# A change to a kernel

A Trainium2 kernel in raw Bass. Each change is traced through the code before it is run; then its result is given, and at the end why.

## The inputs

The reference program's inputs, by name, type and shape:

~~~text
x: float32 [16, 64, 256]
ctx_2048: float32 [16, 64, 256]
mask_BxS2_bk0: bool [16, 64]
L0_attn_Wq: float32 [256, 256]
L0_attn_Wk: float32 [256, 256]
L0_attn_Wv: float32 [256, 256]
L0_attn_Wo: float32 [256, 256]
L0_ffn_w_router: float32 [8, 256]
L0_ffn_wg: float32 [8, 640, 256]
L0_ffn_wu: float32 [8, 640, 256]
L0_ffn_wd: float32 [8, 256, 640]
L0_ffn_sg: float32 [2, 640, 256]
L0_ffn_su: float32 [2, 640, 256]
L0_ffn_sd: float32 [2, 256, 640]
L1_attn_Wq: float32 [256, 256]
L1_attn_Wk: float32 [256, 64]
L1_attn_Wv: float32 [256, 64]
L1_attn_Wo: float32 [256, 256]
L1_attn_lam: float32 [16]
L1_ffn_router_w: float32 [16, 256]
L1_ffn_expert_bias: float32 [16]
L1_ffn_gate_proj: float32 [16, 256, 224]
L1_ffn_up_proj: float32 [16, 256, 224]
L1_ffn_down_proj: float32 [16, 224, 256]
~~~

## The kernel

This version passes the check below. Parts that the changes do not touch are left out, as marked.

~~~python
from contextlib import ExitStack
import numpy as np
import concourse.bass as bass
from concourse import mybir
F32 = mybir.dt.float32
F32R = mybir.dt.float32r
BF16 = mybir.dt.bfloat16
U8 = mybir.dt.uint8
ALU = mybir.AluOpType
ACT = mybir.ActivationFunctionType
AX = mybir.AxisListType.X
P = 128
BATCH, SEQ, D = 16, 64, 256
TOKENS = BATCH * SEQ
TILES = TOKENS // P
# ... lines 16 to 21 left out
JP = 2
EPS = 1e-5
NEG = -1e30
XH = 8
GT = P // XH
SB, G4 = 4, 4
E0, SHARED0, I0, TOP0 = 8, 2, 640, 2
E1, I1, TOP1 = 16, 224, 4
# ... lines 30 to 33 left out
FIXED1 = E1
MORE1 = (TOKENS * TOP1 - E1) // P
BLOCKS1 = FIXED1 + MORE1
# ... lines 37 to 39 left out
W1 = C * 2 * I1 + 2 * D
W_SLOTS1 = 4
FAR = 16384.0
K_ID, K_COS, K_SIN0, K_SIN1, K_H16, K_B8, K_CAUSAL, K_TRI0, K_TRI1, K_ONE4, K_COS1, K_TOK, K_REG, K_PAD = (
    0, 128, 144, 160, 176, 184, 192, 256, 320, 576, 580, 596, 604, 620)
K_ALL = 621
# ... lines 46 to 55 left out
        self.eng, self.sem, self.per_round = eng, sem, per_round
    def start(self, i, n=0):
        self.base, self.n = i * self.per_round, n
    def done(self, ins):
        ins.then_inc(self.sem, 1)
        self.n += 1
# ... lines 62 to 70 left out
def decoder_kernel(nc, x, consts, routing, w_attn0, ctx_rows, ctx_cols, ctx_lhs, mask, w_shared0, w_routed0, w_attn1, lam, bias1, w_ffn1,
                   out, ctx_dram, rows0_dram, y0_dram, rows1_dram, y1_dram):
    with ExitStack() as whole:
        X = whole.enter_context(nc.sbuf_tensor("X", [P, TILES, D], F32))
        K = whole.enter_context(nc.sbuf_tensor("K", [P, K_ALL], F32))
        KR = whole.enter_context(nc.sbuf_tensor("KR", [P, R_ALL], F32))
        ps = whole.enter_context(nc.psum_tensor("ps", [P, 8, 512], F32))
        with nc.sbuf_tensor("XN", [P, TILES, D], F32) as XN, \
                nc.sbuf_tensor("xh", [P, C, TOKENS], F32R) as xh, \
                nc.sbuf_tensor("xl", [P, C, TOKENS], F32R) as xl, \
                nc.sbuf_tensor("dest0", [P, TOP0, TILES], mybir.dt.int32) as dest0, \
                nc.sbuf_tensor("wk0", [P, TOP0, TILES], F32) as wk0, \
                nc.sbuf_tensor("eb0", [P, BLOCKS0], mybir.dt.int32) as eb0:
            attention0(nc, x, consts, routing, w_attn0, ctx_rows, ctx_cols, mask, X, XN, xh, xl, K, KR, ps, dest0, wk0, eb0, rows0_dram,
                       rows1_dram)
            routed_experts(nc, "f0", w_shared0, w_routed0, rows0_dram, y0_dram, X, XN, xh, xl, K, ps, dest0, wk0, eb0)
        eb1 = whole.enter_context(nc.sbuf_tensor("eb1", [P, MORE1], mybir.dt.int32))
        rb1 = whole.enter_context(nc.sbuf_tensor("rb1", [P, MORE1], mybir.dt.int32))
        own1 = whole.enter_context(nc.sbuf_tensor("own1", [P, BLOCKS1, E1], F32))
        rw1 = [whole.enter_context(nc.sbuf_tensor(f"rw1{n}", [P, W1], F32)) for n in range(W_SLOTS1)]
        w1_loaded = [nc.alloc_semaphore(f"w1_loaded{n}") for n in range(W_SLOTS1)]
        attention1(nc, w_attn1, ctx_rows, ctx_lhs, lam, bias1, X, K, KR, ps, ctx_dram, rows1_dram, w_ffn1, rw1, w1_loaded, eb1, rb1, own1)
        sparse_experts(nc, "f1", w_ffn1, rows1_dram, y1_dram, X, K, KR, ps, rw1, w1_loaded, eb1, rb1, own1, out)
# ... lines 94 to 122 left out
def place_tokens(nc, dve, step, KR, tri, n_experts, top, n_blocks, sel, comb, prefix, count, more, nb, base, wide, dst, m, low,
                 destf, dest, wk, ebf, eb):
# ... lines 125 to 139 left out
    step.done(nc.vector.scalar_tensor_tensor(out=dst[:, :, :], in0=bc(base[:, :], 1, TILES), scalar=float(P), in1=prefix,
                                             op0=ALU.mult, op1=ALU.add))
    step.wait()
    nc.vector.scalar_tensor_tensor(out=m[:, :, :], in0=sel, scalar=-FAR, in1=dst[:, :, :], op0=ALU.mult, op1=ALU.add)
    after = wide[:, 0:n_blocks * E].rearrange("p (b e) -> p b e", e=E)
# ... lines 145 to 147 left out
    for k in range(top):
# ... lines 149 to 152 left out
        if k == 0:
            nc.vector.tensor_scalar(eb[:, :], ebf[:, :], float(E - 1), None, ALU.min)
# ... lines 155 to 158 left out
        step.done(nc.vector.scalar_tensor_tensor(out=m[:, :, :], in0=hit[:, :, :], scalar=2 * FAR, in1=m[:, :, :],
                                                 op0=ALU.mult, op1=ALU.add))
# ... lines 161 to 168 left out
def attention0(nc, x, consts, routing, w_attn, ctx_rows, ctx_cols, mask, X, XN, xh, xl, K, KR, ps, dest, wk, eb, rows_dram,
# ... lines 170 to 172 left out
    with ctx:
        def sb(name, shape, dt=F32):
            return ctx.enter_context(nc.sbuf_tensor("a_" + name, shape, dt))
        def slots(name, shape, dt=F32):
            return [sb(f"{name}{s}", shape, dt) for s in range(2)]
        def sem(name):
            semaphores.append(nc.alloc_semaphore("a_" + name))
            return semaphores[-1]
# ... lines 181 to 195 left out
        chosen = sb("chosen", [P, TILES * E0], BF16)
        upper = sb("upper", [P, P], BF16)
        ones = sb("ones", [P, P], BF16)
# ... lines 199 to 288 left out
        ident = K[:, K_ID:K_ID + P]
# ... lines 290 to 295 left out
        def _(sp):
            sp.dma_start(K[:], consts).then_inc(loaded, 16)
# ... lines 298 to 325 left out
        def _(pool):
# ... lines 327 to 330 left out
            nc.gpsimd.memset(ones[:], 1.0)
# ... lines 332 to 357 left out
        def _(dve):
# ... lines 359 to 366 left out
            nc.vector.tensor_copy(causal[:], K[:, K_CAUSAL:K_CAUSAL + SEQ])
# ... lines 368 to 381 left out
            def rope(i, s):
                dve.wait_ge(qk_ready, i * 2 + s + 1)
                q3 = bank(s, 1).rearrange("p (h d) -> p h d", d=HD)
                nc.vector.tensor_tensor(qk[s][:].rearrange("p (h d) -> p h d", d=HD), q3,
                                        bc(K[:, K_COS:K_COS + HD], 1, 2 * HEADS), ALU.mult)
                q4 = bank(s, 1).rearrange("p (h d e) -> p h d e", d=HD // 2, e=2)
                sin = bc(K[:, K_SIN0:K_SIN0 + HD], 1, 2 * HEADS).rearrange("p h (d e) -> p h d e", e=2)
# ... lines 389 to 392 left out
            def place_k(i, s):
                dve.wait_ge(kT_turned, i * 2 + s + 1)
                kT = bank(s, 1)[:, 0:2 * P].rearrange("p (c b k) -> p c b k", c=C, b=B2)
                for c in range(C):
                    ins = nc.vector.tensor_tensor(
                        Kbd[s][:, c].rearrange("p b (h k) -> p b h k", h=CH), bc(kT[:, c], 2, CH),
                        bc(bc(K[:, K_H16:K_H16 + CH], 1, B2), 3, SEQ), ALU.mult)
# ... lines 400 to 500 left out
            rank_and_combine(nc, dve, rstep, scores, K[:, K_TRI0:K_TRI0 + E0 * E0], E0, TOP0,
                             cmp, eq, rank, sums, comb)
            nc.vector.tensor_copy(chosen[:], rank[:]).then_inc(chosen_ready, 1)
# ... lines 504 to 506 left out
            place_tokens(nc, dve, pstep, KR, K[:, K_TRI0:K_TRI0 + E0 * E0], E0, TOP0, BLOCKS0,
                         rank[:].rearrange("p (t e) -> p t e", t=TILES), comb[:],
                         ps[:, 0, 0:TILES * E0].rearrange("p (t e) -> p t e", t=TILES), ps[:, 1, 0:E0],
                         more, nblk, base, wide, dst, room, low, destf, dest, wk, ebf, eb).then_inc(slots_ready, 1)
# ... lines 511 to 589 left out
        def _(pe):
# ... lines 591 to 715 left out
            nc.tensor.matmul(ps[:, 0, 0:TILES * E0], upper[:], chosen[:], start=True, stop=False, skip_group_check=True)
            for t in range(1, TILES):
                nc.tensor.matmul(ps[:, 0, t * E0:TILES * E0], ones[:], chosen[:, 0:(TILES - t) * E0], start=False,
                                 stop=(t == TILES - 1), skip_group_check=True)
            for t in range(TILES):
                mm = nc.tensor.matmul(ps[:, 1, 0:E0], ones[:], chosen[:, t * E0:(t + 1) * E0], start=(t == 0), stop=(t == TILES - 1))
            mm.then_inc(counted, 1)
    end_program(nc, semaphores)
def routed_experts(nc, tag, w_shared, w_routed, rows_dram, y_dram, X, XN, xh, xl, K, ps, dest, wk, eb):
# ... lines 725 to 728 left out
    W_SLOTS, H_SLOTS = 4, 4
    GU = 2 * C * P
    WC = GU + D
    R_SLOTS, X_SLOTS = 3, 6
# ... lines 733 to 736 left out
    RW = RD + I0 // P * D
    T_LAG, D_LAG = 2, 3
    with ctx:
        def sb(name, shape, dt=F32):
            return ctx.enter_context(nc.sbuf_tensor(f"{tag}_{name}", shape, dt))
        def sem(name):
            semaphores.append(nc.alloc_semaphore(f"{tag}_{name}"))
            return semaphores[-1]
        raw = [sb(f"raw{n}", [P, WC]) for n in range(W_SLOTS)]
        wh = [sb(f"wh{n}", [P, WC], F32R) for n in range(W_SLOTS)]
        wl = [sb(f"wl{n}", [P, WC], F32R) for n in range(W_SLOTS)]
# ... lines 748 to 753 left out
        rw = [sb(f"rw{n}", [P, RW]) for n in range(R_SLOTS)]
        xs = [sb(f"xs{n}", [P, D]) for n in range(X_SLOTS)]
# ... lines 756 to 761 left out
        w_loaded = [sem(f"w_loaded{n}") for n in range(W_SLOTS)]
# ... lines 763 to 771 left out
        down_done = sem("down_done")
# ... lines 773 to 776 left out
        scattered = sem("scattered")
        rw_loaded = [sem(f"rw_loaded{n}") for n in range(R_SLOTS)]
        xs_loaded = [sem(f"xs_loaded{n}") for n in range(X_SLOTS)]
# ... lines 780 to 792 left out
        ident = K[:, K_ID:K_ID + P]
        acc = [[ps[:, 4 + 2 * c + t, :] for t in range(HALVES)] for c in range(C)]
        @block.sync
        def _(sp):
            for j in range(SHARED_CHUNKS):
                if j >= W_SLOTS:
                    sp.wait_ge(wh_ready, j - W_SLOTS + 1)
                    sp.wait_ge(wl_ready, j - W_SLOTS + 1)
                sp.dma_start(raw[j % W_SLOTS][:], w_shared[j]).then_inc(w_loaded[j % W_SLOTS], 16)
            def load_weights(b):
                expert = sp.value_load(eb[0:1, b:b + 1], min_val=0, max_val=E0 - 1)
                if b >= R_SLOTS:
                    sp.wait_ge(r_down, PER * (b - R_SLOTS + 1))
                sp.dma_start(rw[b % R_SLOTS][:], w_routed[expert]).then_inc(rw_loaded[b % R_SLOTS], 16)
            def load_rows(b):
                if b >= X_SLOTS:
                    sp.wait_ge(x_turned, b - X_SLOTS + 1)
                sp.dma_start(xs[b % X_SLOTS][:], rows_dram[b * P:(b + 1) * P]).then_inc(xs_loaded[b % X_SLOTS], 16)
# ... lines 811 to 813 left out
            for b in range(R_SLOTS):
                load_weights(b)
            sp.wait_ge(scattered, 16 * TILES * TOP0)
            for b in range(X_SLOTS):
                load_rows(b)
            for b in range(BLOCKS0):
                if b + X_SLOTS < BLOCKS0:
                    load_rows(b + X_SLOTS)
                if b + R_SLOTS < BLOCKS0:
                    load_weights(b + R_SLOTS)
# ... lines 824 to 827 left out
        def _(pool):
            for t in range(TILES):
                for k in range(TOP0):
                    pool.indirect_dma_start(rows_dram, bass.IndirectOffsetOnAxis(ap=dest[:, k, t:t + 1], axis=0), XN[:, t, :], None
                                            ).then_inc(scattered, 16)
# ... lines 833 to 839 left out
        def _(act):
            def split(j):
                act.wait_ge(w_loaded[j % W_SLOTS], 16 * (j // W_SLOTS + 1))
                if j >= W_SLOTS:
                    act.wait_ge(down_done, (j - W_SLOTS + 1) * HALVES)
                nc.scalar.copy(wh[j % W_SLOTS][:], raw[j % W_SLOTS][:]).then_inc(wh_ready, 1)
            def high_h(u):
                act.wait_ge(h_ready, u + 1)
                if u >= H_SLOTS:
                    act.wait_ge(down_done, u - H_SLOTS + 1)
# ... lines 850 to 882 left out
        def _(dve):
            def split(j):
                dve.wait_ge(wh_ready, j + 1)
                nc.vector.tensor_tensor(wl[j % W_SLOTS][:], raw[j % W_SLOTS][:], wh[j % W_SLOTS][:].bitcast(F32),
# ... lines 887 to 941 left out
        def _(pe):
# ... lines 943 to 946 left out
            def gate_up(u):
                j, t = u // HALVES, u % HALVES
                w = j % W_SLOTS
# ... lines 950 to 961 left out
            def down(u):
                j, t = u // HALVES, u % HALVES
                w = j % W_SLOTS
# ... lines 965 to 970 left out
                mm.then_inc(down_done, 1)
# ... lines 972 to 985 left out
            def turn_x(b):
                pe.wait_ge(xs_loaded[b % X_SLOTS], 16 * (b // X_SLOTS + 1))
                if b >= 1:
                    pe.wait_ge(x_kept, b)
                for c in range(C):
                    mm = nc.tensor.transpose(ps[:, 6, c * P:(c + 1) * P], xs[b % X_SLOTS][:, c * P:(c + 1) * P], ident)
                mm.then_inc(x_turned, 1)
            def routed_gate_up(u):
# ... lines 994 to 1000 left out
                for c in range(C):
                    off = c * 2 * I0 + 2 * at
                    mm = nc.tensor.matmul(ps[:, u % 4, 0:2 * n], xT[b % 2][:, c, :], rw[b % R_SLOTS][:, off:off + 2 * n],
# ... lines 1004 to 1013 left out
            def routed_down(u):
# ... lines 1015 to 1019 left out
                for c in range(n // P):
                    off = RD + (at // P + c) * D
                    mm = nc.tensor.matmul(ps[:, 7, 0:D], rhT[u % 3][:, c, :], rw[b % R_SLOTS][:, off:off + D],
# ... lines 1023 to 1050 left out
def attention1(nc, w_attn, ctx_rows, ctx_lhs, lam, bias, X, K, KR, ps, ctx_dram, rows_dram, w_ffn, rw, w_loaded, eb, rb, own):
# ... lines 1052 to 1060 left out
    GROUPS = GT // GROUP
# ... lines 1062 to 1064 left out
    R_STEPS, D_STEPS, B_STEPS = 10, 2, 10
    SCORE_AT, EXP_AT, RELU_AT, PROBS_AT, WEIGH_AT = (1, 2), (3, 4), (8, 10), (11, 13), 14
    M_TURN = [0] + [5 * b - 1 for b in range(1, SB)]
    G_TURN = [g + 1 + (g + 1) // G4 - (g == GT - 1) for g in range(GT)]
    TURNS = GT + SB
    VS = 32
    assert sorted(M_TURN + G_TURN) == list(range(TURNS))
    with ctx:
        def sb(name, shape, dt=F32):
            return ctx.enter_context(nc.sbuf_tensor("b_" + name, shape, dt))
        def slots(name, shape, dt=F32):
            return [sb(f"{name}{s}", shape, dt) for s in range(2)]
        def sem(name):
            semaphores.append(nc.alloc_semaphore("b_" + name))
            return semaphores[-1]
# ... lines 1080 to 1097 left out
        hit = slots("hit", [P, TOP1, E1])
        slot_at = slots("slot_at", [P, E1])
        destf = slots("destf", [P, TOP1])
        dest = slots("dest", [P, TOP1], mybir.dt.int32)
        row = slots("row", [P, ROW1])
        chosen = sb("chosen", [P, TILES * E1], BF16)
        upper = sb("upper", [P, P], BF16)
        ones = sb("ones", [P, P], BF16)
        share = sb("share", [P, E1])
# ... lines 1107 to 1112 left out
        after = sb("after", [P, MORE1, E1])
# ... lines 1114 to 1142 left out
        vraw = slots("vraw", [P, C, GT * 8])
# ... lines 1144 to 1199 left out
        logits_ready = sem("logits_ready")
        logits_kept = sem("logits_kept")
        l_max = sem("l_max")
        l_exp = sem("l_exp")
        rank_step = sem("rank_step")
        chosen_ready = sem("chosen_ready")
        row_ready = sem("row_ready")
        hit_ready = sem("hit_ready")
        ones_set = sem("ones_set")
        prefixed = sem("prefixed")
        counted = sem("counted")
        slots_read = sem("slots_read")
        dest_step = sem("dest_step")
        dest_ready = sem("dest_ready")
        scattered = sem("scattered")
        block_step = sem("block_step")
        block = ctx.enter_context(nc.Block())
        ident = K[:, K_ID:K_ID + P]
        PAIR_LOOP = TILES // 2
        def four(i):
            return (i * 2 - 2, 0, i - 1), (i * 2 - 1, 1, i - 1), (i * 2, 0, i), (i * 2 + 1, 1, i)
        @block.sync
        def _(sp):
            sp.dma_start(W[:], w_attn).then_inc(loaded, 16)
            sp.dma_start(biast[:], bc(bias, 0, P)).then_inc(loaded, 16)
            for jj in range(2):
                sp.dma_start(lamt[jj * SEQ:(jj + 1) * SEQ], bc(lam[jj], 0, SEQ)).then_inc(loaded, 16)
            def load_v(t, s):
                sp.dma_start(vraw[s][:], ctx_lhs[t]).then_inc(ctx_loaded[s], 16)
# ... lines 1229 to 1239 left out
            sp.wait_ge(ctx_low, 1)
            sp.dma_start(ctx_dram[1].rearrange("t p d -> p t d"), clow[:].bitcast(F32)).then_inc(ctx_stored, 16)
            sp.wait_ge(ctx_stored, 32)
            sp.wait_ge(bufs_set, 3)
            for s in range(2):
                place_ctx(s, s)
            for i in range(1, PAIR_LOOP):
                for s in range(2):
                    sp.wait_ge(vt_ready, i * 2 + s - 1)
                    load_v(i * 2 + s, s)
                    sp.wait_ge(ret_ready, i * 2 + s - 1)
                    place_ctx(i * 2 + s, s)
            for n in range(W_SLOTS1):
                sp.dma_start(rw[n][:], w_ffn[n]).then_inc(w_loaded[n], 16)
            sp.wait_ge(scattered, 16 * TOP1 * TILES)
        @block.gpsimd
        def _(pool):
            step = Steps(pool, pool_step, POOL_STEPS)
            nc.gpsimd.memset(half[:], -0.5)
            nc.gpsimd.memset(ones[:], 1.0).then_inc(ones_set, 1)
            for s in range(2):
                nc.gpsimd.memset(Vbd[s][:], 0.0)
                nc.gpsimd.memset(VT[s][:], 0.0).then_inc(vt_cleared, 1)
                pool.wait_ge(vt_cleared, s + 1)
                for b in range(SB):
                    at = 16 * (b % 2) + 8
                    for c in range(C):
                        nc.gpsimd.memset(VT[s][:, c * SB + b, :, at:at + 8], 1.0)
            nc.gpsimd.memset(Cx[0][:].bitcast(F32), 0.0).then_inc(bufs_set, 1)
# ... lines 1269 to 1274 left out
            def differences(tile, b):
# ... lines 1276 to 1278 left out
                eb = e[s][:, u].rearrange("p u g h k -> p (u g h) k")
                step.done(nc.gpsimd.tensor_tensor(eb, eb, bc(w[s][:, u].rearrange("p u g h -> p (u g h)"), 2, SEQ), ALU.mult))
# ... lines 1281 to 1283 left out
                                        ALU.subtract).then_inc(diff_ready, 1)
            def normalise_diff(tile, b):
                t, s, _ = tile
                u = slice(b * JP, (b + 1) * JP)
                pool.wait_ge(relu_ready, t * B2 + b + 1)
                pool.wait_ge(dsum_ready, t * B2 + b + 1)
                db = d[s][:, u].rearrange("p u g k -> p (u g) k")
                nc.gpsimd.tensor_tensor(db, db, bc(dsum[s][:, b * JP * KV:(b + 1) * JP * KV], 2, SEQ), ALU.mult).then_inc(probs_ready, 1)
            def scatter(t):
                pool.wait_ge(row_ready, 2 * t + 2)
                pool.wait_ge(dest_ready, t + 1)
                for k in range(TOP1):
                    pool.indirect_dma_start(rows_dram.rearrange("b p d -> (b p) d"),
                                            bass.IndirectOffsetOnAxis(ap=dest[t % 2][:, k:k + 1], axis=0), row[t % 2][:], None
                                            ).then_inc(scattered, 16)
            def advance(a, c):
                if c is not None:
# ... lines 1301 to 1307 stand in the diff
                    for b in range(B2):
                        differences(a, b)
                    for b in range(B2):
                        normalise_diff(a, b)
                    step.end()
                    rsqrt(a, 1)
            advance((0, 0, 0), None)
            advance((1, 1, 0), None)
            for i in range(1, PAIR_LOOP):
                z, y, a, b = four(i)
# ... lines 1318 to 1323 stand in the diff
        def _(dve):
            a_steps = Steps(dve, a_step, A_STEPS)
            c_steps = Steps(dve, c_step, C_STEPS)
            r_steps = Steps(dve, rank_step, R_STEPS)
            d_steps = Steps(dve, dest_step, D_STEPS)
            b_steps = Steps(dve, block_step, B_STEPS)
            nc.vector.memset(Cx[1][:].bitcast(F32), 0.0).then_inc(c1_cleared, 1)
            nc.vector.tensor_copy(idb[:], ident).then_inc(set_up, 1)
            nc.vector.tensor_copy(upper[:], KR[:, R_UP:R_UP + P])
            nc.vector.tensor_copy(causal[:], K[:, K_CAUSAL:K_CAUSAL + SEQ]).then_inc(set_up, 1)
            nc.vector.tensor_copy(sel[:], bc(ident.rearrange("p (b r) -> p b r", b=SB), 2, 3)).then_inc(set_up, 1)
# ... lines 1335 to 1340 left out
            for s in range(2):
                for b in range(SB):
                    one = K[QROWS:KROWS, K_ONE4:K_ONE4 + G4]
                    ins = nc.vector.tensor_copy(Cx[s][QROWS:KROWS, b], bc(one, 2, D))
                ins.then_inc(bufs_set, 1)
            dve.wait_ge(loaded, 64)
            dve.wait_ge(ctx_high, 1)
            nc.vector.tensor_tensor(clow[:], craw[:], chigh[:].bitcast(F32), ALU.subtract).then_inc(ctx_low, 1)
            def normalise(steps, t, n, k):
                steps.done(nc.vector.bn_stats(stats[n][:], xt[n][:]))
                steps.wait()
                nc.vector.tensor_copy(seen[n][:], stats[n][:])
                steps.done(nc.vector.bn_aggr(mv[n][:], stats[n][:]))
                steps.wait()
                nc.vector.tensor_scalar(veps[n][:], mv[n][:, 1:2], EPS, None, ALU.add).then_inc(var_ready[k], 1)
            def apply_norm(t, n, k):
                dve.wait_ge(rstd_ready[k], t + 1)
                if k == 2 and t >= 2:
                    dve.wait_ge(scattered, 16 * TOP1 * (t - 1))
                to = row[t % 2][:, 0:D] if k == 2 else xn[n][:]
                nc.vector.tensor_scalar(to, xt[n][:], mv[n][:, 0:1], rstd[n][:], ALU.subtract, ALU.mult).then_inc(xn_ready[k], 1)
            def take(tile):
                t, s, _ = tile
                a_steps.start(t)
                a_steps.done(nc.vector.tensor_copy(xt[s][:], X[:, t, :]))
                a_steps.wait()
                normalise(a_steps, t, s, 0)
            def rope(tile):
                t, s, _ = tile
                dve.wait_ge(qk_ready, t + 1)
                src = ps[:, 1, 0:320]
                nc.vector.tensor_tensor(qk[s][:].rearrange("p (h d) -> p h d", d=HD), src.rearrange("p (h d) -> p h d", d=HD),
                                        bc(K[:, K_COS1:K_COS1 + HD], 1, HEADS + KV), ALU.mult)
                q4 = src.rearrange("p (h e d) -> p h e d", e=2, d=HD // 2)
                sin = bc(K[:, K_SIN1:K_SIN1 + HD], 1, HEADS + KV).rearrange("p h (e d) -> p h e d", e=2)
# ... lines 1376 to 1379 left out
            def place_k(tile):
                t, s, _ = tile
                dve.wait_ge(kT_turned, t + 1)
                nc.vector.tensor_tensor(Kbd[s][:], bc(ps[:, 1, 0:SEQ], 1, BLK), bc(K[:, K_B8:K_B8 + BLK], 2, SEQ),
# ... lines 1384 to 1448 left out
                c_steps.done(nc.vector.tensor_copy(X[:, t, :], xt[2][:]))
                c_steps.end()
            def place(t):
                s = t % 2
                d_steps.start(t)
                dve.wait_ge(slots_read, t + 1)
                dve.wait_ge(hit_ready, t + 1)
                d_steps.done(nc.vector.tensor_tensor(hit[s][:], hit[s][:], bc(slot_at[s][:], 1, TOP1), ALU.mult))
                d_steps.wait()
                d_steps.done(nc.vector.tensor_reduce(destf[s][:], hit[s][:], AX, ALU.add))
# ... lines 1459 to 1474 stand in the diff
                r_steps.start(t)
                dve.wait_ge(l_exp, t + 1)
                r_steps.done(nc.vector.reciprocal(lsum[s][:], lsum[s][:]))
                r_steps.wait()
                r_steps.done(nc.vector.tensor_scalar(probs[s][:], lexp[s][:], lsum[s][:], None, ALU.mult))
                r_steps.wait()
                other, mine = bc(probs[s][:], 1, E1), bc(probs[s][:], 2, E1)
                nc.vector.tensor_tensor(above[:], other, mine, ALU.is_gt)
                r_steps.done(nc.vector.tensor_tensor(equal[:], other, mine, ALU.is_equal))
                r_steps.wait()
            def count_above(tile):
                t, s, _ = tile
                tri = K[:, K_TRI1:K_TRI1 + E1 * E1].rearrange("p (e f) -> p e f", f=E1)
# ... lines 1488 to 1493 left out
            def pick(tile):
                t, s, _ = tile
                r_steps.done(nc.vector.tensor_scalar(picked[s][:], rank[s][:], float(TOP1) - 0.5, None, ALU.is_lt))
                r_steps.wait()
                nc.vector.tensor_copy(chosen[:, t * E1:(t + 1) * E1], picked[s][:]).then_inc(chosen_ready, 1)
# ... lines 1499 to 1501 left out
                nc.vector.tensor_tensor(hit[s][:], bc(rank[s][:], 1, TOP1), bc(KR[:, R_BLK:R_BLK + TOP1], 2, E1),
                                        ALU.is_equal).then_inc(hit_ready, 1)
                r_steps.wait()
                r_steps.done(nc.vector.reciprocal(total[s][:], total[s][:]))
                nc.vector.tensor_scalar(row[s][:, D + E1:ROW1], rank[s][:], float(TOKENS), K[:, K_TOK + t:K_TOK + t + 1],
                                        ALU.mult, ALU.add).then_inc(row_ready, 1)
                r_steps.wait()
                nc.vector.tensor_scalar(row[s][:, D:D + E1], kept[s][:], total[s][:], None, ALU.mult).then_inc(row_ready, 1)
                r_steps.end()
            def assign_blocks():
                b_steps.start(0)
# ... lines 1513 to 1519 stand in the diff
                b_steps.done(nc.vector.tensor_reduce(extra[:], big[:], AX, ALU.add))
                b_steps.wait()
                tri = K[:, K_TRI1:K_TRI1 + E1 * E1].rearrange("p (e f) -> p e f", f=E1)
                nc.vector.tensor_scalar(skip[:], extra[:], -1.0, float(REGION1), ALU.mult, ALU.add)
                b_steps.done(nc.vector.tensor_tensor(square[:], bc(extra[:], 1, E1), tri, ALU.mult))
                b_steps.wait()
                b_steps.done(nc.vector.tensor_reduce(ahead[:], square[:], AX, ALU.add))
                b_steps.wait()
                b_steps.done(nc.vector.tensor_tensor(upto[:], ahead[:], extra[:], ALU.add))
                b_steps.wait()
                b_steps.done(nc.vector.tensor_tensor(after[:], bc(upto[:], 1, MORE1), bc(KR[:, R_BLK:R_BLK + MORE1], 2, E1), ALU.is_le))
                b_steps.wait()
                nc.vector.tensor_reduce(ebf[:], after[:], AX, ALU.add)
                b_steps.done(nc.vector.tensor_tensor(past[:], after[:], bc(skip[:], 1, MORE1), ALU.mult))
                b_steps.wait()
                nc.vector.tensor_scalar(ebf[:], ebf[:], float(E1 - 1), None, ALU.min)
                b_steps.done(nc.vector.tensor_reduce(rbf[:], past[:], AX, ALU.add))
                b_steps.wait()
                nc.vector.tensor_copy(eb[:], ebf[:])
                b_steps.done(nc.vector.tensor_tensor(rbf[:], rbf[:], KR[:, R_BLK + 1:R_BLK + 1 + MORE1], ALU.add))
                b_steps.wait()
                nc.vector.tensor_scalar(rb[:], rbf[:], float(SPARE1), None, ALU.min)
                nc.vector.tensor_tensor(own[:, FIXED1:BLOCKS1], bc(ebf[:], 2, E1), bc(iota, 1, MORE1), ALU.is_equal)
                b_steps.end()
# ... lines 1544 to 1594 left out
                    keep_pT(a)
                if c is not None:
                    pick(c)
                if a is not None:
                    add_attention(a)
                    apply_norm(a[0], a[1], 1)
            advance((0, 0, 0), None, None)
            advance((1, 1, 0), (0, 0, 0), None)
            for i in range(1, PAIR_LOOP):
                z, y, a, b = four(i)
                advance(a, y, z)
# ... lines 1606 to 1615 stand in the diff
            def keep_xT(t, n, k, bank):
                act.wait_ge(xn_turned[k], t + 1)
                nc.scalar.copy(xT[n][:], ps[:, bank, 0:D].rearrange("p (c t) -> p c t", c=C)).then_inc(xT_ready[k], 1)
            def place_v(tile):
                t, s, _ = tile
                act.wait_ge(v_ready, t + 1)
                for h in range(2):
                    at = slice(h * SEQ, (h + 1) * SEQ)
                    src = ps[at, 2, 0:B2 * 2 * HD].rearrange("p (b g d) -> p b g d", b=B2, g=2)
                    ins = nc.scalar.copy(Vbd[s][at, :, :, h * HD:(h + 1) * HD], src)
                ins.then_inc(v_placed, 1)
# ... lines 1627 to 1630 left out
            def exps(tile, b):
                t, s, _ = tile
                act.wait_ge(shifted, t * UNITS + b + 3)
                eb = e[s][:, b * JP:(b + 1) * JP].rearrange("p u g h k -> p (u g h k)")
                nc.scalar.activation(eb, eb, ACT.Exp, scale=SC).then_inc(exp_ready, 1)
# ... lines 1636 to 1682 left out
            def advance(a, b, c):
# ... lines 1684 to 1702 left out
                if b is not None:
                    for g in range(GT):
                        if g % G4 == G4 - 1 and g < GT - 1:
# ... lines 1706 to 1740 left out
        def _(pe):
# ... lines 1742 to 1886 left out
            def count_in_front(t, at):
                pe.wait_ge(chosen_ready, t + 1)
                if t == 0:
                    pe.wait_ge(ones_set, 1)
                for n in range(t + 1):
                    mm = nc.tensor.matmul(at, upper[:] if n == t else ones[:], chosen[:, n * E1:(n + 1) * E1], start=(n == 0), stop=(n == t))
                mm.then_inc(prefixed, 1)
            def advance(a, b, c):
# ... lines 1895 to 1898 left out
                    keep_busy(14)
                    for n in range(2):
                        first_scores(b, n)
                    keep_busy(6)
                    for n in range(2, 2 * C):
                        first_scores(b, n)
                if a is not None:
                    turn_xn(a[0], a[1], 0, 0)
                if c is not None:
                    turn_xn(c[0], 2, 2, OUT)
# ... lines 1909 to 1915 stand in the diff
                if b is not None:
                    turn_max(b, 0)
                if a is not None and b is None:
                    turn_qk(a)
                    for j in range(JP):
                        score(a, j)
                    for n in range(B2):
                        turn_probs(a, n)
                    weigh_values(a)
                    project_out(a)
                if b is not None:
                    for g in range(GT):
                        block_of, j = g // G4, g % G4
                        if j == G4 - 1 and g < GT - 1:
                            turn_max(b, block_of + 1)
                        second_scores(b, g)
                        if j < 2 and block_of + 1 < SB:
                            for n in range(2):
# ... lines 1934 to 1940 stand in the diff
                        if a is not None:
                            if g == 0:
                                turn_qk(a)
                            for j, due in enumerate(SCORE_AT):
                                if g == due:
                                    score(a, j)
                            for n, due in enumerate(PROBS_AT):
                                if g == due:
# ... lines 1949 to 1954 stand in the diff
            pe.wait_ge(loaded, 64)
            pe.wait_ge(set_up, 4)
            advance((0, 0, 0), None, None)
            advance((1, 1, 0), (0, 0, 0), None)
            for i in range(1, PAIR_LOOP):
                z, y, a, b = four(i)
                advance(a, y, z)
                advance(b, a, y)
# ... lines 1963 to 1977 stand in the diff
        def sb(name, shape, dt=F32):
            return ctx.enter_context(nc.sbuf_tensor(f"{tag}_{name}", shape, dt))
# ... lines 1980 to 1985 stand in the diff
        h = [sb(f"h{n}", [P, HID]) for n in range(2)]
        hT = [sb(f"hT{n}", [P, 2, P]) for n in range(2)]
        aux = [sb(f"aux{n}", [P, 2, E1]) for n in range(2)]
        pick = [sb(f"pick{n}", [P, 2]) for n in range(A_SLOTS)]
        to = [sb(f"to{n}", [P, 1], mybir.dt.int32) for n in range(A_SLOTS)]
        ys = [sb(f"ys{n}", [P, D]) for n in range(Y_SLOTS)]
        nowhere = sb("nowhere", [P, BLOCKS1])
        yk = [sb(f"yk{t}", [P, TOP1, D]) for t in range(TILES)]
        xs_loaded = [sem(f"xs_loaded{n}") for n in range(X_SLOTS)]
        h_set = sem("h_set")
# ... lines 1996 to 1998 left out
        scored = sem("scored")
        silu = sem("silu")
        h_ready = sem("h_ready")
        h_turned = sem("h_turned")
        h_kept = sem("h_kept")
        down_done = sem("down_done")
        aux_masked = sem("aux_masked")
        picked = sem("picked")
        to_ready = sem("to_ready")
        y_kept = sem("y_kept")
# ... lines 2009 to 2014 stand in the diff
        block = ctx.enter_context(nc.Block())
# ... lines 2016 to 2028 stand in the diff
                else:
                    at = sp.value_load(rb[0:1, b - FIXED1:b - FIXED1 + 1], min_val=0, max_val=SPARE1)
                if b >= X_SLOTS:
# ... lines 2032 to 2043 stand in the diff
            for t in range(TILES):
                sp.dma_start(yk[t][:], per_tile[t]).then_inc(yk_loaded[t], 16)
            for t in range(TILES):
                sp.wait_ge(x_added, t + 1)
                sp.dma_start(out[:, t, :], X[:, t, :]).then_inc(stored, 16)
            sp.wait_ge(stored, 16 * TILES)
        @block.gpsimd
        def _(pool):
            for n in range(2):
                ins = nc.gpsimd.memset(h[n][:, I1:HID], 0.0)
            ins.then_inc(h_set, 1)
            for b in range(BLOCKS1):
                pool.wait_ge(to_ready, b + 1)
# ... lines 2057 to 2069 stand in the diff
                    act.wait_ge(h_ready, b - 1)
# ... lines 2071 to 2076 stand in the diff
            def keep_x(b):
                dve.wait_ge(x_turned, b + 1)
                if b >= 2:
                    dve.wait_ge(scored, b - 1)
                nc.vector.tensor_copy(xT[b % 2][:].rearrange("p c t -> p (c t)"), ps[:, 6, 0:D]).then_inc(x_kept, 1)
            def pick_own(b):
                dve.wait_ge(xs_loaded[b % X_SLOTS], 16 * (b // X_SLOTS + 1))
                nc.vector.tensor_tensor(aux[b % 2][:], xs[b % X_SLOTS][:, D:ROW1].rearrange("p (a e) -> p a e", a=2), bc(own[:, b, :], 1, 2),
                                        ALU.mult).then_inc(aux_masked, 1)
                dve.wait_ge(aux_masked, b + 1)
                if b >= A_SLOTS:
                    dve.wait_ge(y_kept, b - A_SLOTS + 1)
                nc.vector.tensor_reduce(pick[b % A_SLOTS][:], aux[b % 2][:], AX, ALU.add).then_inc(picked, 1)
            def address(b):
                dve.wait_ge(picked, b + 1)
                if b >= A_SLOTS:
                    dve.wait_ge(y_sent[b % Y_SLOTS], 16 * (b // Y_SLOTS))
                nc.vector.tensor_tensor(to[b % A_SLOTS][:], pick[b % A_SLOTS][:, 1:2], nowhere[:, b:b + 1], ALU.min).then_inc(to_ready, 1)
            def keep_y(b):
                dve.wait_ge(down_done, b + 1)
                nc.vector.tensor_scalar(ys[b % Y_SLOTS][:], ps[:, 7, 0:D], pick[b % A_SLOTS][:, 0:1], None, ALU.mult).then_inc(y_kept, 1)
            nc.vector.tensor_scalar(nowhere[:], KR[:, R_BLK:R_BLK + BLOCKS1], float(P), K[:, K_PAD:K_PAD + 1], ALU.mult,
# ... lines 2099 to 2102 left out
            for b in range(BLOCKS1):
                dve.wait_ge(silu, b + 1)
                if b >= 2:
                    dve.wait_ge(h_turned, b - 1)
                nc.vector.tensor_tensor(h[b % 2][:, 0:I1], gate[b % 2][:], ps[:, b % 4, I1:GU], ALU.mult).then_inc(h_ready, 1)
                if b + 1 < BLOCKS1:
                    keep_x(b + 1)
                pick_own(b)
                address(b)
                if b >= 2:
                    keep_y(b - 2)
# ... lines 2114 to 2122 stand in the diff
        @block.tensor
        def _(pe):
            def turn_x(b):
                pe.wait_ge(xs_loaded[b % X_SLOTS], 16 * (b // X_SLOTS + 1))
                if b >= 1:
                    pe.wait_ge(x_kept, b)
                for c in range(C):
                    mm = nc.tensor.transpose(ps[:, 6, c * P:(c + 1) * P], xs[b % X_SLOTS][:, c * P:(c + 1) * P], ident)
                mm.then_inc(x_turned, 1)
            def gate_up(b):
                pe.wait_ge(w_loaded[b % W_SLOTS], 16 * (b // W_SLOTS + 1))
# ... lines 2134 to 2136 left out
                for c in range(C):
                    mm = nc.tensor.matmul(ps[:, b % 4, 0:GU], xT[b % 2][:, c, :], rw[b % W_SLOTS][:, c * GU:(c + 1) * GU],
# ... lines 2139 to 2147 left out
            def down(b):
# ... lines 2149 to 2151 left out
                for c, n in enumerate((P, I1 - P)):
                    mm = nc.tensor.matmul(ps[:, 7, 0:D], hT[b % 2][0:n, c, :], rw[b % W_SLOTS][0:n, DN + c * D:DN + (c + 1) * D],
                                          start=(c == 0), stop=(c == 1))
                mm.then_inc(down_done, 1)
            turn_x(0)
            for b in range(BLOCKS1):
                gate_up(b)
                if b + 1 < BLOCKS1:
# ... lines 2160 to 2164 left out
            turn_h(BLOCKS1 - 1)
            for b in range(BLOCKS1 - 2, BLOCKS1):
                down(b)
    end_program(nc, semaphores)
def tables():
# ... lines 2170 to 2186 left out
    k[:, K_REG:K_REG + E1] = np.arange(E1) * TOKENS
    k[:, K_PAD] = TOP1 * TOKENS + p
# ... lines 2189 to 2194 left out
def kernel(x, ctx_2048, mask_BxS2_bk0, L0_attn_Wq, L0_attn_Wk, L0_attn_Wv, L0_attn_Wo, L0_ffn_w_router, L0_ffn_wg,
# ... lines 2196 to 2226 left out
    arrays = {
# ... lines 2228 to 2233 left out
        "ctx_lhs": ctx.reshape(TILES, GT, 8, C, P).transpose(0, 4, 3, 1, 2),
# ... lines 2235 to 2250 left out
    y1 = nc.dram_tensor("y1", (TOP1 * TOKENS + BLOCKS1 * P, D), F32).ap()
# ... lines 2252 to 2254 left out
~~~

## The check

Each version is built for the chip and then run in the instruction-level simulator with its race detector on. The run must end, and the outputs must be finite and agree with the reference within bounds. A version can fail by a data race, a semaphore race, a deadlock, NaN or inf, wrong values, a read of memory that it has not written, or a refusal by the build. The simulator fills memory that was never written with NaN and refuses most reads of bytes that still belong to an earlier tile.

## Change 1, to the kernel above

~~~diff
--- before.py
+++ after.py
@@ -1301,7 +1301,7 @@
                     rsqrt(c, 2)
                 if a is not None:
                     rsqrt(a, 0)
-                if c is not None and c[0] > 0:
+                if c is not None and 0 < c[0] < TILES - 1:
                     scatter(c[0] - 1)
                 if a is not None:
                     step.start(a[0])
@@ -1318,6 +1318,7 @@
                 advance(a, z)
                 advance(b, y)
             advance(None, (TILES - 2, 0, None))
+            scatter(TILES - 2)
             advance(None, (TILES - 1, 1, None))
             scatter(TILES - 1)
         @block.vector
@@ -1459,16 +1460,20 @@
                 d_steps.wait()
                 nc.vector.tensor_copy(dest[s][:], destf[s][:]).then_inc(dest_ready, 1)
                 d_steps.end()
+            def take_slots(t):
+                dve.wait_ge(prefixed, t + 1)
+                nc.vector.tensor_tensor(slot_at[t % 2][:], ps[:, t % 2, 0:E1], K[:, K_REG:K_REG + E1], ALU.add).then_inc(slots_read, 1)
+                place(t)
             def take_logits(tile):
                 t, s, _ = tile
                 dve.wait_ge(logits_ready, t + 1)
                 nc.vector.tensor_tensor(lg[s][:], ps[:, OUT, 0:E1], biast[:], ALU.add).then_inc(logits_kept, 1)
-                if t > 0:
+                if 0 < t < TILES - 1:
                     dve.wait_ge(prefixed, t)
                     nc.vector.tensor_tensor(slot_at[1 - s][:], ps[:, OUT, D:D + E1], K[:, K_REG:K_REG + E1], ALU.add).then_inc(slots_read, 1)
                 dve.wait_ge(logits_kept, t + 1)
                 nc.vector.tensor_reduce(lmax[s][:], lg[s][:], AX, ALU.max, negate=True).then_inc(l_max, 1)
-                if t > 0:
+                if 0 < t < TILES - 1:
                     place(t - 1)
             def compare(tile):
                 t, s, _ = tile
@@ -1513,7 +1518,7 @@
                 dve.wait_ge(counted, 1)
                 iota = KR[:, R_BLK:R_BLK + E1]
                 nc.vector.tensor_tensor(own[:, 0:FIXED1], bc(iota, 2, FIXED1), bc(iota, 1, FIXED1), ALU.is_equal)
-                b_steps.done(nc.vector.tensor_scalar(share[:], ps[:, 1, 0:E1], 1.0 / P, None, ALU.mult))
+                b_steps.done(nc.vector.tensor_scalar(share[:], ps[:, 2, 0:E1], 1.0 / P, None, ALU.mult))
                 b_steps.wait()
                 b_steps.done(nc.vector.tensor_tensor(big[:], bc(share[:], 2, REGION1 - 1), bc(KR[:, R_BLK + 1:R_BLK + REGION1], 1, E1), ALU.is_gt))
                 b_steps.wait()
@@ -1606,10 +1611,9 @@
                 advance(b, a, y)
             last = (TILES - 1, 1, PAIR_LOOP - 1)
             advance(None, last, (TILES - 2, 0, PAIR_LOOP - 1))
+            take_slots(TILES - 2)
             advance(None, None, last)
-            dve.wait_ge(prefixed, TILES)
-            nc.vector.tensor_tensor(slot_at[1][:], ps[:, 0, 0:E1], K[:, K_REG:K_REG + E1], ALU.add).then_inc(slots_read, 1)
-            place(TILES - 1)
+            take_slots(TILES - 1)
             assign_blocks()
         @block.scalar
         def _(act):
@@ -1909,7 +1913,7 @@
                 if a is not None:
                     project(a)
                 if c is not None:
-                    if c[0] > 0:
+                    if 0 < c[0] < TILES - 1:
                         pe.wait_ge(xT_ready[2], c[0] + 1)
                         count_in_front(c[0] - 1, ps[:, OUT, D:D + E1])
                     route(c)
@@ -1934,7 +1938,7 @@
                                 first_scores(b, 2 * C * (block_of + 1) + 2 * j + n)
                         if g == GROUP + 1 and c is not None:
                             pe.wait_ge(logits_kept, c[0] + 1)
-                            if c[0] > 0:
+                            if 0 < c[0] < TILES - 1:
                                 pe.wait_ge(slots_read, c[0])
                         if g > GROUP and (g - 1) % GROUP == 0:
                             weigh_ctx(b, (g - 1) // GROUP - 1)
@@ -1949,6 +1953,8 @@
                                     turn_probs(a, n)
                             if g == WEIGH_AT:
                                 weigh_values(a)
+                        if a is None and g == GT - 4:
+                            count_in_front(c[0], ps[:, 0, 0:E1])
                     weigh_ctx(b, GROUPS - 1)
                     if a is not None:
                         project_out(a)
@@ -1963,15 +1969,15 @@
             last = (TILES - 1, 1, PAIR_LOOP - 1)
             advance(None, last, (TILES - 2, 0, PAIR_LOOP - 1))
             advance(None, None, last)
-            count_in_front(TILES - 1, ps[:, 0, 0:E1])
+            count_in_front(TILES - 1, ps[:, 1, 0:E1])
             for t in range(TILES):
-                mm = nc.tensor.matmul(ps[:, 1, 0:E1], ones[:], chosen[:, t * E1:(t + 1) * E1], start=(t == 0), stop=(t == TILES - 1))
+                mm = nc.tensor.matmul(ps[:, 2, 0:E1], ones[:], chosen[:, t * E1:(t + 1) * E1], start=(t == 0), stop=(t == TILES - 1))
             mm.then_inc(counted, 1)
     end_program(nc, semaphores)
 def sparse_experts(nc, tag, w_dram, rows_dram, y_dram, X, K, KR, ps, rw, w_loaded, eb, rb, own, out):
     ctx = ExitStack()
     semaphores = list(w_loaded)
-    W_SLOTS, X_SLOTS, Y_SLOTS, A_SLOTS = W_SLOTS1, 6, 4, 4
+    W_SLOTS, X_SLOTS, Y_SLOTS, A_SLOTS = 2 * W_SLOTS1, 10, 4, 4
     GU, HID = 2 * I1, 2 * P
     DN = C * GU
     with ctx:
@@ -1980,6 +1986,8 @@
         def sem(name):
             semaphores.append(nc.alloc_semaphore(f"{tag}_{name}"))
             return semaphores[-1]
+        rw = rw + [sb(f"rw{n}", [P, W1]) for n in range(W_SLOTS1, W_SLOTS)]
+        w_loaded = w_loaded + [sem(f"w_loaded{n}") for n in range(W_SLOTS1, W_SLOTS)]
         xs = [sb(f"xs{n}", [P, ROW1]) for n in range(X_SLOTS)]
         xT = [sb(f"xT{n}", [P, C, P]) for n in range(2)]
         gate = [sb(f"gate{n}", [P, I1]) for n in range(2)]
@@ -2009,6 +2017,7 @@
         y_sent = [sem(f"y_sent{n}") for n in range(Y_SLOTS)]
         yk_loaded = [sem(f"yk_loaded{t}") for t in range(TILES)]
         half_sum = sem("half_sum")
+        odd_sum = sem("odd_sum")
         whole_sum = sem("whole_sum")
         x_added = sem("x_added")
         stored = sem("stored")
@@ -2016,13 +2025,6 @@
         ident = K[:, K_ID:K_ID + P]
         @block.sync
         def _(sp):
-            def load_weights(b):
-                if b < FIXED1:
-                    expert = b
-                else:
-                    expert = sp.value_load(eb[0:1, b - FIXED1:b - FIXED1 + 1], min_val=0, max_val=E1 - 1)
-                sp.wait_ge(down_done, b - W_SLOTS + 1)
-                sp.dma_start(rw[b % W_SLOTS][:], w_dram[expert]).then_inc(w_loaded[b % W_SLOTS], 16)
             def load_rows(b):
                 if b < FIXED1:
                     at = b * REGION1
@@ -2032,12 +2034,8 @@
                     sp.wait_ge(x_turned, b - X_SLOTS + 1)
                     sp.wait_ge(aux_masked, b - X_SLOTS + 1)
                 sp.dma_start(xs[b % X_SLOTS][:], rows_dram[at]).then_inc(xs_loaded[b % X_SLOTS], 16)
-            for b in range(X_SLOTS):
+            for b in range(BLOCKS1):
                 load_rows(b)
-            for b in range(W_SLOTS, BLOCKS1):
-                if b + X_SLOTS - W_SLOTS < BLOCKS1:
-                    load_rows(b + X_SLOTS - W_SLOTS)
-                load_weights(b)
             for n in range(Y_SLOTS):
                 sp.wait_ge(y_sent[n], 16 * ((BLOCKS1 + Y_SLOTS - 1 - n) // Y_SLOTS))
             per_tile = y_dram[0:TOP1 * TOKENS].rearrange("(k t p) d -> t p k d", k=TOP1, p=P)
@@ -2057,13 +2055,26 @@
                 pool.wait_ge(y_kept, b + 1)
                 pool.indirect_dma_start(y_dram, bass.IndirectOffsetOnAxis(ap=to[b % A_SLOTS][:, 0:1], axis=0), ys[b % Y_SLOTS][:], None
                                         ).then_inc(y_sent[b % Y_SLOTS], 16)
+            for t in range(1, TILES, 2):
+                pool.wait_ge(yk_loaded[t], 16)
+                nc.gpsimd.tensor_tensor(yk[t][:, 0:2], yk[t][:, 0:2], yk[t][:, 2:4], ALU.add).then_inc(odd_sum, 1)
         @block.scalar
         def _(act):
+            def load_weights(b):
+                if b < FIXED1:
+                    expert = b
+                else:
+                    expert = act.value_load(eb[0:1, b - FIXED1:b - FIXED1 + 1], min_val=0, max_val=E1 - 1)
+                if b >= W_SLOTS:
+                    act.wait_ge(down_done, b - W_SLOTS + 1)
+                act.dma_start(rw[b % W_SLOTS][:], w_dram[expert]).then_inc(w_loaded[b % W_SLOTS], 16)
             def keep_hT(b):
                 act.wait_ge(h_turned, b + 1)
                 if b >= 2:
                     act.wait_ge(down_done, b - 1)
                 nc.scalar.copy(hT[b % 2][:].rearrange("p c t -> p (c t)"), ps[:, 4 + b % 2, 0:HID]).then_inc(h_kept, 1)
+            for b in range(W_SLOTS1, W_SLOTS):
+                load_weights(b)
             for b in range(BLOCKS1):
                 act.wait_ge(scored, b + 1)
                 if b >= 2:
@@ -2071,6 +2082,8 @@
                 nc.scalar.activation(gate[b % 2][:], ps[:, b % 4, 0:I1], ACT.Silu).then_inc(silu, 1)
                 if b >= 1:
                     keep_hT(b - 1)
+                if b >= 2 and b - 2 + W_SLOTS < BLOCKS1:
+                    load_weights(b - 2 + W_SLOTS)
             keep_hT(BLOCKS1 - 1)
         @block.vector
         def _(dve):
@@ -2114,9 +2127,12 @@
             for b in range(BLOCKS1 - 2, BLOCKS1):
                 keep_y(b)
             for t in range(TILES):
-                dve.wait_ge(yk_loaded[t], 16)
-                nc.vector.tensor_tensor(yk[t][:, 0:2], yk[t][:, 0:2], yk[t][:, 2:4], ALU.add).then_inc(half_sum, 1)
-                dve.wait_ge(half_sum, t + 1)
+                if t % 2:
+                    dve.wait_ge(odd_sum, t // 2 + 1)
+                else:
+                    dve.wait_ge(yk_loaded[t], 16)
+                    nc.vector.tensor_tensor(yk[t][:, 0:2], yk[t][:, 0:2], yk[t][:, 2:4], ALU.add).then_inc(half_sum, 1)
+                    dve.wait_ge(half_sum, t // 2 + 1)
                 nc.vector.tensor_tensor(yk[t][:, 0], yk[t][:, 0], yk[t][:, 1], ALU.add).then_inc(whole_sum, 1)
                 dve.wait_ge(whole_sum, t + 1)
                 nc.vector.tensor_tensor(X[:, t, :], X[:, t, :], yk[t][:, 0], ALU.add).then_inc(x_added, 1)
~~~

### Trace

1. The diff, in order.
   - Pool `advance`: `scatter(c-1)` now only for `0 < c[0] < TILES - 1`. Touches `row`, `dest`, `scattered`.
   - Pool tail: `scatter(TILES - 2)` goes before `advance(None, (TILES - 1, 1, None))`.
   - Vector: new `take_slots(t)`, PSUM bank `t % 2`. `take_logits` drops its slot work for tile 7.
   - `assign_blocks` reads bank 2 instead of bank 1.
   - Vector tail: `take_slots(TILES - 2)` between the last two advances, then `take_slots(TILES - 1)`.
   - Tensor: `count_in_front` and its waits restricted for tile 7. A new count into bank 0 at `g == GT - 4`. The tail count goes to bank 1, the totals to bank 2.
   - `sparse_experts`: 8 weight slots, 10 row slots, extra `rw` and `w_loaded`. Weight loads move from sync to scalar.
   - Pool does the odd tiles' first sum (`odd_sum`). Vector does the even ones.

2. Sizes. `TOKENS` = 1024, `TILES` = 8, `GT` = 16, `BLOCKS1` = 16 + (4096 - 16)//128 = 47, `MORE1` = 31. Each scatter issues `TOP1` = 4 DMAs of 16, so 64 counts on `scattered` per tile.

3. Are the tensor engine's `prefixed` counts consistent? Tiles 0 to 5 are counted in calls with c = 1 to 6. Tile 6 is counted at g = 12 of `advance(None, last, (TILES - 2, ...))`, the only call with a None and b set. Tile 7 is counted in the tail. So `prefixed` goes 1 to 8. Vector waits for 1 to 6 in `take_logits`, then 7 and 8 in `take_slots`. At c = 6, `pe.wait_ge(slots_read, c[0])` asks for 6, and `take_logits(1..6)` gives 6. The counts agree.

4. Does dropping `xT_ready[2]` for c = 7 expose `route(c)`? That wait stood only under `c[0] > 0` in the passing code, so tile 0's `route` never had it. `route` is left out, but tile 0 must be ordered by something inside it. Vector's reads of the OUT bank in `take_logits(6)` are covered by `logits_kept` 7 and `slots_read` 6, both taken at `g == GROUP + 1` of the c = 6 call.

5. Can the count at g = 12 deadlock? It waits `chosen_ready` >= 7, from `pick(6)`, which stands near the end of vector's `advance`. Vector's work for b = 7 is left out. On the printed tensor side, the first scores of block 3 are issued at g = 8 and 9 and `turn_max(b, 3)` at g = 11, both before g = 12. No printed vector line before `pick` needs g above 12, so no cycle is shown.

6. Banks. The g = 12 count uses bank 0, whose printed user is `turn_xn(a[0], a[1], 0, 0)`, and a is None there. `take_slots(6)` reads bank 0 after `prefixed` 7. The tail writes banks 1 and 2 while that read may run, which are different banks. Bank 2 is read after `counted`. The bank `keep_busy` uses is left out.

7. Is `dest[0]` free when `place(6)` now writes it earlier? Its previous user is `scatter(4)`. `apply_norm(6, ..., 2)` waited `16 * TOP1 * (t - 1)` = 320, which is tiles 0 to 4. Vector passed that before `take_slots(6)`. For this to be sound, nothing from tile 5 may have counted by then: `dest_ready` 6 comes from `place(5)` in `take_logits(6)`, later than `apply_norm(6)`, because the logits depend on the normalised row. That wait is exact.

8. The same test for `apply_norm(7, ..., 2)`. It waits `scattered` >= 64 * 6 = 384, meaning tiles 0 to 5, then writes `row[1][:, 0:D]`, which `scatter(5)` reads.
   - Before the change, `scatter(6)` needed `dest_ready` 7 from `place(6)` inside `take_logits(7)`, after that wait. No more than 384 counts could exist.
   - After it, `take_slots(6)` runs before `advance(None, None, last)` and raises `dest_ready` to 7. Pool then runs `scatter(TILES - 2)` before its `advance(None, (7, ...))`, so before `rsqrt(c, 2)` for tile 7.
   - `apply_norm(7)` first waits `rstd_ready[2]` >= 8, which comes from that later `rsqrt`. So `scatter(6)` has been issued on every schedule before this wait can end, and its 64 counts may arrive before or during it.

9. Does anything make `scatter(5)` complete before `scatter(6)` is issued? Pool's `scatter` waits only `row_ready` and `dest_ready`. Row 14 comes from `pick(6)`, `dest_ready` 7 from `place(6)`. Vector's last printed wait on `scattered` before then is 320. Sync waits for 512 only at the end. No printed line waits for 384 in between.

10. Does being on one Pool queue order them? The Trainium skill's DMA page says completion order is not given by issue order, and that two DMAs in flight on one semaphore let the later one's early engine completions fill the earlier one's count. Here 320 plus a part of `scatter(5)` plus a part of `scatter(6)` can reach 384. The wait can therefore be met by different increments, and `row[1]` may be overwritten while a DMA of tile 5 still reads it.

11. Scalar weight loads. Slots 4 to 7 load first. At b = 2 slot 0 gets block 8 after `down_done` >= 1. The loop's `down` call is left out, but the tail runs only the last two blocks, so it lags by two, and `down(0)` needs `keep_hT(0)`, already issued at b = 1. At b = 40 block 46 loads, with `down_done` >= 39. `eb` index 0 is read at b = 10, written in the preceding block. A DMA issued from scalar is legal.

12. Row loads. For b = 10, `x_turned` >= 1 and `aux_masked` >= 1. Sync carries only these now, so its order is simple. The new `rw` costs 4 * 1408 * 4 = 22528 bytes per partition and the rows 4 * 288 * 4 = 4608, modest growth.

13. Final sums. `half_sum` reaches t//2 + 1 on even t, and `odd_sum` likewise from pool for t = 1, 3, 5, 7. Pool's operands are in SBUF, and pool reaches them after its last scatter. Vector waits for `odd_sum` before reading.

14. Weighing. The fault of steps 8 to 10 exists by structure on every schedule: increments of `scatter(6)` are unordered with the wait for 384. The overwrite of `row[1]` is its consequence. The hidden vector lines of step 5 are a lesser doubt. The forecast is a semaphore race on `scattered`, reported at the tile 7 wait in `apply_norm`.

Verdict before the run: it fails with a semaphore race (chance of passing: 9 in 100).

### Result

The version failed with a semaphore race.

~~~text
SemaphoreRace: DVE (I-6242) waits for semaphore $181 b_scattered >= 384, which can be met by Pool (I-4934) (incremented it to 336), Pool (I-4937) (incremented it to 352), Pool (I-4940) (incremented it to 368), Pool (I-4943) (incremented it to 384) and also by Pool (I-4948) (incremented it to 400), Pool (I-4951) (incremented it to 416), Pool (I-4954) (incremented it to 432), Pool (I-4957) (incremented it to 448): on hardware the wait may pass after either.
~~~

## Trying a fix

Steps 8 to 10 found it. DVE I-6242 is `apply_norm` for tile 7, waiting for 384; the increments to 336 through 384 are `scatter(5)`, those to 400 through 448 the early `scatter(6)`. Pool must see 384 before issuing `scatter(TILES - 2)`, which keeps that early scatter.

~~~diff
--- before.py
+++ after.py
@@ -1319,4 +1319,5 @@
                 advance(b, y)
             advance(None, (TILES - 2, 0, None))
+            pool.wait_ge(scattered, 16 * TOP1 * (TILES - 2))
             scatter(TILES - 2)
             advance(None, (TILES - 1, 1, None))
~~~

Pool has issued only tiles 0 to 5 when it waits, so 64 * 6 = 384 is exact. The increments of `scatter(6)` are then ordered after all those that the tile 7 wait counts. No deadlock follows, since `scatter(5)` is already issued and needs nothing later. What remains is a second fault hidden until now, in the moved weight loads, the eight slots or the banks with left-out users; the printed counts there agree. Chance of passing: 85 in 100.

The patched version passed the check.

The run confirms that ordering `scatter(6)` after the 384 counts closes the reported race, and no second fault showed; the patched version was not run on a chip. The patch cures the fault but gives up the overlap of `scatter(5)` with `scatter(6)`. "Pool must see 384" is too strong: a vector wait for 384 before `take_slots(TILES - 2)` would order them too, through `dest_ready`.

## Why change 1 failed

The message reports a breach of this rule, and the Trainium skill's DMA page describes the hazard behind it: an increment that a wait does not count must be ordered after that wait, or after the increments that the wait counts. In the passing kernel `place(6)` stood in `take_logits(7)`, after vector's wait, and so held the next scatter back.

A chip can be harmed: the DMA page reports stale data from two in-flight DMAs on one semaphore. Here vector could overwrite `row[1][:, 0:D]` while `scatter(5)` reads it (not run).

The trace in hindsight. The forecast was right, by the right cause; steps 8 to 10 decided it. Three remarks go too far. Step 6 says that the tail writes banks 1 and 2 while the read of bank 0 in `take_slots(6)` may run. It cannot: the tail's `count_in_front(7)` first waits for `chosen_ready` 8 from `pick(7)`, and vector reaches that only after `place(6)` has waited for `slots_read` 7, which this read raises. Step 12 says that sync carries only the row loads, but after them it still loads `yk` and stores `out`. Step 7 says that for its wait to be sound nothing from tile 5 may have counted by then. That suffices but is not required: a later increment is also safe when it is ordered after the increments that the wait counts. The patched version relies on this, since `scatter(6)` may still count before vector's wait for tile 7 ends.

Steps 4, 5 and 6 rested partly on left-out lines (`route`, vector's middle `advance`, the bank of `keep_busy`). The patched version leaves those changes as they are and passes, which settles for the simulator the deadlock doubt of step 5 and the bank doubt of step 6, and likewise the weight loads of step 11 and the split sums of step 13.

To carry over. When a DMA is issued earlier than before, recompute every wait on its cumulative semaphore and check that the later DMA's increments are ordered after that wait, or after the increments that it counts. If they are ordered after neither, make the issuing engine, or an engine whose signal it needs before the issue, wait for the earlier count first, or give each buffer slot its own semaphore.
